# A change to a kernel

A Trainium2 kernel in raw Bass. Each change is traced through the code before it is run; then its result is given, and at the end why.

## The inputs

From the reference program:

~~~python
kernel_name = 'mk_decoder_preln_d1_seqx_r4_0c82c5'
~~~

The reference program's inputs, by name, type and shape:

~~~text
x: float32 [16, 128, 256]
ctx_1024: float32 [16, 128, 256]
mask_1x1xSxS2_bk0: bool [1, 1, 128, 128]
L0_attn_W_Q: float32 [16, 64, 256]
L0_attn_b_Q: float32 [16, 64]
L0_attn_W_K: float32 [16, 64, 256]
L0_attn_b_K: float32 [16, 64]
L0_attn_W_V: float32 [16, 64, 256]
L0_attn_b_V: float32 [16, 64]
L0_attn_W_O: float32 [16, 256, 64]
L0_attn_b_O: float32 [256]
L0_xattn_Wq: float32 [256, 256]
L0_xattn_bq: float32 [256]
L0_xattn_Wk: float32 [256, 256]
L0_xattn_bk: float32 [256]
L0_xattn_Wv: float32 [256, 256]
L0_xattn_bv: float32 [256]
L0_xattn_Wo: float32 [256, 256]
L0_xattn_bo: float32 [256]
L0_ffn_gate_w: float32 [8, 256]
L0_ffn_gate_b: float32 [8]
L0_ffn_rms_w: float32 [8]
L0_ffn_w1: float32 [8, 256, 512]
L0_ffn_b1: float32 [8, 512]
L0_ffn_w2: float32 [8, 512, 256]
L0_ffn_b2: float32 [8, 256]
~~~

## The kernel

This version passes the check below. Parts that the changes do not touch are left out, as marked.

~~~python
from collections import namedtuple
from contextlib import ExitStack
import concourse.bass as bass
from concourse import mybir
F32 = mybir.dt.float32
F32R = mybir.dt.float32r
U8 = mybir.dt.uint8
ALU = mybir.AluOpType
ACT = mybir.ActivationFunctionType
AX = mybir.AxisListType
P = 128
D = 256
KD = D // P
GROUPS = 4
TILES = 4
GT = TILES * P
# ... lines 17 to 21 left out
EXPERTS, HID = 8, 512
MCH = EXPERTS * HID // P
PIECE = 512
N1, N2 = 16, 4
# ... lines 26 to 33 left out
def nth(count, ph, g, i):
    return count.credit + GROUPS * sum(count.per[:ph]) + g * count.per[ph] + i + 1
# ... lines 36 to 47 left out
VJ = Count(0, (16, 2, 0))
VJ_F1 = Count(1, (16, 2, 0))
OPROJ = Count(2, (8, 2, 0))
GRP = Count(0, (1, 1, 1))
# ... lines 52 to 63 left out
def build(nc, x, ctxT, mask, pieces, gateT, biases, rows, out):
    with ExitStack() as ctx:
        def sb(name, shape, dt):
            return ctx.enter_context(nc.sbuf_tensor(name, shape, dt))
        def bank(name):
            return ctx.enter_context(nc.psum_tensor(name, [P, 512], F32))
        def sem(name):
            return ctx.enter_context(nc.semaphore(name))
# ... lines 72 to 81 left out
        V = region(4096).rearrange("p (r t h s c) -> p r t h s c", r=2, t=TILES, h=4, s=2)
        K = region(4096).rearrange("p (r s b h c) -> p r s b h c", r=2, s=2, b=TILES, h=2)
        Q = region(2048).rearrange("p (r s c) -> p r s c", r=2, s=2)
# ... lines 85 to 89 left out
        KP = arena[:, KEYS:KEYS + 2048].rearrange("p (r s c) -> p r s c", r=2, s=2)
        KS = arena[0:96, 4096:12288].rearrange("p (r u h t) -> p r u h t", r=2, u=4, h=2)
        QS = arena[0:96, 12288:16384].rearrange("p (r u t) -> p r u t", r=2, u=4)
        PT = sb("PT", [P, 2, 2, 512], F32R)
        XT = sb("XT", [P, 2, KD, GT], F32R)
        CT = [sb("CT", [P, 2, KD, GT], F32R)[:, :, :, :],
# ... lines 96 to 99 left out
        xs = sb("xs", [P, GROUPS * TILES, D], F32)
        xn = sb("xn", [P, TILES, D], F32)
        craw = sb("craw", [P, KD * GT], F32)
        yo = craw[:, :].rearrange("p (t d) -> p t d", t=TILES)
# ... lines 104 to 106 left out
        rowc = sb("rowc", [P, 2 * D + 2 * EXPERTS], F32)
        b2sum = sb("b2sum", [P, D], F32)
# ... lines 109 to 112 left out
        mhalf = sb("mhalf", [P, TILES], F32)
# ... lines 114 to 116 left out
        st = sb("st", [P, TILES, 6], F32)
        mv = sb("mv", [P, TILES, 2], F32)
        ve = sb("ve", [P, TILES], F32)
        rstd = sb("rstd", [P, TILES], F32)
        lg = sb("lg", [P, 5, TILES * EXPERTS], F32)
        gs = sb("gs", [P, 8, TILES], F32)
        oraw = sb("oraw", [P, 2, 512], F32)
        opart = sb("opart", [P, 512], F32)
        b2raw = sb("b2raw", [EXPERTS, D], F32)
        b2half = sb("b2half", [EXPERTS, 2, D], F32R)
        ones = sb("ones", [P, P], F32R)
        stage = nc.dram_tensor("stage", (2, 2, 2, P, GT), F32, kind="Internal").ap()
# ... lines 129 to 135 stand in the diff
        b2_ps = sem("b2_ps")
        b2_sum = sem("b2_sum")
        ready_b = sem("ready_b")
        c_in = sem("c_in")
# ... lines 140 to 144 left out
        w_split = sem("w_split")
# ... lines 146 to 170 left out
        v_ps = sem("v_ps")
        v_hi = sem("v_hi")
        v_lo = sem("v_lo")
# ... lines 174 to 187 left out
        ln_x = sem("ln_x")
# ... lines 189 to 205 left out
        pe_gate = sem("pe_gate")
        dve_gate = sem("dve_gate")
        pool_gate = sem("pool_gate")
        LGV = 12
# ... lines 210 to 215 stand in the diff
        V1 = ({9: (0, BOTH), 10: (1, BOTH)},
              {12: (0, (0,)), 13: (0, (1,)), 14: (1, (0,)), 15: (1, (1,))})
        XT1 = ((3, 4), (2, 3))
        ALL = tuple(range(TILES))
# ... lines 220 to 222 left out
        NORM_PARTED = {-3: ALL[:2], -2: ALL[2:]}
# ... lines 224 to 226 left out
        def opening(g):
            return isinstance(g, int) and g == 0
        def parted(ph, g):
            return ph == 0 and not opening(g) or ph == 1 and opening(g)
        def tokens_t(ph, g):
            if ph == 0:
                return XT if g % 2 else CT[0]
            return XA if ph == 1 and opening(g) else XT
        def steps(name, ph, g, v, lag=0):
            v -= lag
            ahead = ph == 2 or ph == 1 and g > 0
            if name == "quad":
                q = v - SCORES[ph]
                return [(q,)] if 0 <= q < QUADS else []
# ... lines 241 to 246 stand in the diff
            if name in ("qk_out", "v_out"):
                return [(j,) for j, halves in steps(name.split("_")[0], ph, g, v - 1) if 1 in halves]
            if name == "proj":
                q = v - SCORES[ph]
                if ph == 0:
                    return [(q // 2, (2 * (q % 2), 2 * (q % 2) + 1))] if 0 <= q < QUADS else []
                return {8: [(0, (0, 1))], 9: [(0, (2, 3))], 16: [(1, (0, 1))],
                        17: [(1, (2, 3))]}.get(q, [])
# ... lines 255 to 263 left out
            if parted(ph, g) and name in ("stats", "norm", "aggr"):
                tiles = {"stats": STATS1[1], "norm": NORM_PARTED, "aggr": {AGGR1[1]: None}}[name]
                return [] if v not in tiles else [()] if name == "aggr" else [(tiles[v],)]
            if parted(ph, g) and name[:2] == "xt":
                return []
            if name in ("stats", "norm"):
                tiles = (STATS1 if name == "stats" else NORM1)[ahead]
                return [(tiles[v],)] if v in tiles else []
# ... lines 272 to 281 left out
        def run(order, does, ph, g, earlier, slots=PERIOD, later=()):
# ... lines 283 to 314 left out
        def bank1(g, i):
            return (A0, A1)[(i + (g == 0)) % 2]
        def v2_raw(g, job):
            return bank1(g, 4 + job)[:, :].rearrange("p (u h c) -> p u h c", h=2, c=DH2)
# ... lines 319 to 322 left out
        def weight_ready(eng, j):
            i = WEIGHTS[j]
            if i in BY_DVE:
                eng.wait_ge(w_split, BY_DVE.index(i) + 1)
# ... lines 327 to 346 stand in the diff
             ("v", "v", (0, 0)), ("qk", "qk", (0, 0))),
            (("pv", "quad", (2, 5)), ("scores", "quad", (0, 0)), ("proj", "proj", (4, 6)),
             ("xt1", "xt1", (0, 0)), ("v", "v", (0, 0)), ("qk", "qk", (0, 0)),
             ("xt0", "xt0", (0, 0)), ("transpose", "quad", (1, 3))),
            (("xt1", "xt1", (0, 0)), ("qk", "qk", (0, 0)), ("v", "v", (0, 0)), ("xt0", "xt0", (0, 0))))
        ACT_ORDER = (
            (("probs", "quad", (2, 4)), ("xp", "xp_out", (0, 0)), ("v", "v_out", (0, 0)),
             ("qk", "qk_out", (0, 0)), ("exp", "quad", (0, 1)), ("out", "quad", (2, 5))),
            (("probs", "quad", (2, 4)), ("exp", "quad", (0, 1)), ("out", "quad", (2, 5)),
             ("xt1", "xt1_out", (0, 0)), ("v", "v_out", (0, 0)), ("qk", "qk_out", (0, 0)),
             ("xt0", "xt0_out", (0, 0))),
            (("xt1", "xt1_out", (0, 0)), ("qk", "qk_out", (0, 0)), ("v", "v_out", (0, 0)),
             ("xt0", "xt0_out", (0, 0))))
        DVE_ORDER = (
            (("inverse", "quad", (1, 2)), ("out", "quad", (3, 5)), ("probs", "quad", (2, 4)),
             ("max", "quad", (0, 0)), ("residual", "residual", (4, 6)),
             ("v", "v_out", (0, 0)), ("xp", "xp_out", (0, 0)), ("qk", "qk_out", (0, 0)), ("stats", "stats", (0, 0)),
             ("aggr", "aggr", (0, 0)), ("norm", "norm", (0, 0))),
            (("inverse", "quad", (1, 2)), ("probs", "quad", (2, 4)), ("out", "quad", (3, 5)),
             ("max", "quad", (0, 0)), ("xt1", "xt1_out", (0, 0)), ("v", "v_out", (0, 0)),
             ("qk", "qk_out", (0, 0)), ("xt0", "xt0_out", (0, 0)), ("stats", "stats", (0, 0)),
             ("aggr", "aggr", (0, 0)), ("norm", "norm", (0, 0)), ("residual", "residual", (4, 6))),
            (("xt1", "xt1_out", (0, 0)), ("qk", "qk_out", (0, 0)), ("v", "v_out", (0, 0)),
# ... lines 370 to 377 left out
             ("ctx", "ctx", (0, 0))),
            (("aggr", "aggr", (0, 0)),))
        block = ctx.enter_context(nc.Block())
# ... lines 381 to 391 stand in the diff
                weight_ready(sp, j - 4)
                sp.dma_start(wst[:, j % 4, :], pieces[w_piece(j)]).then_inc(w_in[j % 4], 16)
                if 6 <= j < 5 + GROUPS:
                    tokens(j - 5)
                if j == 10:
                    context(0)
            def experts(g):
                for j in range(4):
                    if isinstance(g, int):
                        weight_ready(sp, N1 + N2 - 4 + j)
                    else:
                        sp.wait_ge(e_split, g * 4 + j - 3)
                    sp.dma_start(wst[:, j, :], pieces[N1 + N2 + g * 4 + j]).then_inc(w_in[j], 16)
            def stack_free(g, r):
                if opening(g):
                    sp.wait_ge(k_zero, 2 * r + 2)
                    if r:
                        sp.wait_ge(oproj, nth(OPROJ, 0, GROUPS - 1, CHUNKS1 - 1))
                    else:
                        sp.wait_ge(qk_ps, nth(QK, 0, GROUPS - 1, 15))
                else:
                    sp.wait_ge(scores_ps, nth(SLOT, 1, g, 8 * r + 7 - QUADS))
            def stack_keys(g, r):
                sp.wait_ge(qk_lo, nth(QK_F1, 1, g, CROSS.index((r, 1))))
                if g > 0:
                    sp.wait_ge(kq_in[r], KQ_IN * g)
                for s in range(2):
                    sp.dma_start(stage[r, 0, s], KP[:, r, s, :].bitcast(F32)).then_inc(k_staged, 16)
                stack_free(g, r)
                sp.wait_ge(k_staged, STAGED * (2 * g + r + 1))
# ... lines 422 to 426 left out
            def stack_queries(g, r):
                sp.wait_ge(qk_lo, nth(QK_F1, 1, g, CROSS.index((r, 0))))
                if g > 0:
                    sp.wait_ge(kq_in[r], KQ_IN * g)
                for s in range(2):
                    sp.dma_start(stage[r, 1, s], Q[:, r, s, :].bitcast(F32)).then_inc(q_staged, 16)
                stack_free(g, r)
                sp.wait_ge(q_staged, STAGED * (2 * g + r + 1))
# ... lines 435 to 437 left out
            for g in range(GROUPS):
                if g + 1 < GROUPS:
                    sp.wait_ge(c_lo, nth(CTX, 1, g, 0))
# ... lines 441 to 446 left out
            with sp.Fori(0, GROUPS) as g:
                sp.wait_ge(fin, g + 1)
                sp.dma_start(out[g], yo).then_inc(out_dma, 16)
            sp.wait_ge(out_dma, GROUPS * 16)
        @block.tensor
        def _(pe):
            def three(acc, lhs, rhs, first=True, last=True, shared=False):
                for i, (a, b) in enumerate(((0, 0), (0, 1), (1, 0))):
                    mm = pe.matmul(acc, lhs[a], rhs[b], start=first and i == 0,
                                   stop=last and i == 2, skip_group_check=shared)
                return mm
# ... lines 458 to 462 left out
            def bank_free(g, i):
                if g > 0 and i == 0:
                    pe.wait_ge(v_lo, nth(VJ_F1, 1, g - 1, g == 1))
                elif g == 0 and i == 0:
                    pe.wait_ge(v_lo, nth(VJ_F1, 0, GROUPS - 1, 15))
# ... lines 468 to 474 left out
            def project_qk(ph, g, job, halves):
                if ph == 0:
                    c, is_k = job // 2, (job + 1) % 2
                    i, col, src, bank = 4 * (c // 2) + is_k, (c % 2) * P, tokens_t(ph, g), bank_qk(ph, g, job)
                    if not (opening(g) and job in (0, 1, 3)):
                        pe.wait_ge(qk_lo, nth(QK_F1, ph, g, job - 2 if opening(g) and job == 2 else job - 1))
                    if job == 0:
                        if opening(g):
                            keep_busy(5)
                        tokens_done(ph, g, KD - 1)
                else:
                    c, is_k = CROSS[job]
                    i, col, src, bank = N1 + is_k, c * P, CT[g % 2] if is_k else tokens_t(1, g), bank1(g, job)
                    if 0 in halves:
# ... lines 489 to 491 left out
                    else:
                        tokens_done(1, g, halves[-1])
                weight_ready(pe, w_order(i) - 1)
                for k in halves:
                    mm = three(bank[:, :], [piece(i, s, k, col, col + P) for s in (0, 1)],
                               [src[:, s, k, :] for s in (0, 1)], k == 0, k == KD - 1)
                if 1 in halves:
# ... lines 499 to 522 stand in the diff
                if 1 in halves:
                    mm.then_inc(v_ps, 1)
            def scores(ph, g, n):
                c = n // 2
# ... lines 527 to 530 left out
                if ph == 1 and n == 0 and opening(g):
# ... lines 532 to 538 left out
                for j in range(2):
                    b = 2 * (n % 2) + j
                    acc, at = S[n % 2][:, 256 * j:256 * (j + 1)], slice(b * P, (b + 1) * P)
                    if ph == 0:
                        r = c % 2
                        mm = three(acc, [Q[:, r, s, at] for s in (0, 1)],
                                   [K[:, r, s, b, :, :].rearrange("p h c -> p (h c)") for s in (0, 1)])
                    else:
                        r, u = c // 4, c % 4
                        mm = pe.matmul(acc.rearrange("p (h c) -> p h c", h=2), QS[:, r, u, at],
                                       KS[:, r, u, :, at], start=False, stop=True, skip_group_check=True)
                mm.then_inc(scores_ps, 1)
# ... lines 551 to 558 stand in the diff
                mm.then_inc(pt_ps, 1)
            def probs_v(ph, g, n):
                c = n // 2
                pe.wait_ge(pt_lo, nth(SLOT_F1, ph, g, n))
                if ph == 0 or n % 2 == 0:
                    pe.wait_ge(o_sum, nth(OUT_F1, ph, g, (n if ph == 0 else n // 2) - 1))
                if ph == 0:
                    cp = c // 2
                    if n % 4 < 2:
                        pe.wait_ge(v_lo, nth(VJ_F1, ph, g, 4 * cp + 2 * (n % 2) + 1))
                    for u in range(4):
                        b, h = 2 * (n % 2) + u // 2, u % 2
                        v4 = V[:, cp % 2, b, 2 * (c % 2) + h, :, :]
                        pe.matmul(O[:, u * P:(u + 1) * P], v4.rearrange("p s c -> p (s c)"),
                                  PT[:, n % 2, 0, u * P:(u + 1) * P], start=True, stop=False,
                                  skip_group_check=True)
                        mm = pe.matmul(O[0:DH1, u * P:(u + 1) * P], v4[:, 0, :],
                                       PT[:, n % 2, 1, u * P:(u + 1) * P], start=False, stop=True,
                                       skip_group_check=True)
                else:
                    if n < 2:
                        pe.wait_ge(v_lo, nth(VJ_F1, ph, g, n))
                    for u in range(4):
                        b, h = 2 * (n % 2) + u // 2, u % 2
                        mm = three(O[0:32, b * P:(b + 1) * P],
# ... lines 584 to 586 left out
                mm.then_inc(pv_ps, 1)
            def project_out(ph, g, c, tiles):
                chunks = CHUNKS1 if ph == 0 else 2
                if ph == 0:
                    pe.wait_ge(o_lo, nth(SPLIT_F2, ph, g, 2 * c + tiles[0] // 2))
                    i, k = 4 * (c // 2) + 3, c % 2
                else:
                    pe.wait_ge(o_lo, nth(SPLIT_F2, ph, g, c))
                    i, k = N1 + 3, c
                if c == 0:
                    if ph == 0 and opening(g):
# ... lines 598 to 600 left out
                for t in tiles:
                    mm = three(Y[t // 2][:, (t % 2) * D:(t % 2 + 1) * D],
                               [AT[:, c % 2, s, t * P:(t + 1) * P] for s in (0, 1)],
                               [piece(i, s, k, 0, D) for s in (0, 1)],
                               c == 0 and t % 2 == 0, c == chunks - 1, True)
# ... lines 606 to 616 stand in the diff
            def transpose_part(ph, g, i):
                pe.wait_ge(ln_x, nth(GRP, ph, g, 0))
                pe.wait_ge(v_lo, nth(VJ_F1, 0, g - 1 if ph == 0 else GROUPS - 1, 10 + i))
                pe.wait_ge(xp_lo, xpe(ph, g, i - 1))
                for j in range(2):
                    t, k = i // 2 * 2 + j, i % 2
                    mm = pe.transpose(A1[:, D + j * P:D + (j + 1) * P], xn[:, t, k * P:(k + 1) * P],
                                      ident[:, :])
                mm.then_inc(xp_ps, 1)
            def transpose_group(ph, g, k):
                if ph == 0 and opening(g):
                    free = (None, None)
                elif ph == 1 and g > 0:
                    free = ((v_lo, nth(VJ_F1, 1, g - 1, g > 1)), (qk_lo, nth(QK_F1, 1, g, 0)))
                else:
                    free = ((v_lo, nth(VJ_F1, ph, g, -1)), (qk_lo, nth(QK_F1, ph, g, -1)))
                transpose_tokens(ph, g, (A1, A0), free, (k,))
            def keep_busy(count):
                for _ in range(count):
# ... lines 636 to 642 stand in the diff
                    mm.then_inc(b2_ps, 1)
            pe.wait_ge(warm, 1)
            keep_busy(20)
            pe.wait_ge(ready, 2)
            def up(g, m):
# ... lines 648 to 651 left out
                for k in range(KD):
                    mm = three(H[m % 4][:, :], [arena[:, m * 2 * PIECE + s * PIECE + k * P:
# ... lines 654 to 656 left out
                mm.then_inc(f1_ps, 1)
            def down(g, m):
# ... lines 659 to 661 left out
                for t in range(TILES):
                    mm = three(Y[t // 2][:, (t % 2) * D:(t % 2 + 1) * D],
                               [PT[:, m % 2, s, t * P:(t + 1) * P] for s in (0, 1)],
                               [piece(m, s, 1, 0, D) for s in (0, 1)],
                               m == 0 and t % 2 == 0, m == MCH - 1, True)
                mm.then_inc(f2_ps, 1)
            def logits(g):
                pe.wait_ge(xt_lo, xte(2, g, KD - 1))
                for t in range(TILES):
                    for i, (k, s) in enumerate(((0, 0), (0, 1), (1, 0), (1, 1))):
                        mm = pe.matmul(T[:, t * 2 * EXPERTS:(t + 1) * 2 * EXPERTS],
# ... lines 673 to 675 left out
                mm.then_inc(lg_ps, 1)
# ... lines 677 to 686 left out
            attentions(pe, PE_ORDER, {
                "slot": between_slots,
                "scores": scores, "transpose": transpose_probs, "pv": probs_v, "proj": project_out,
                "qk": project_qk, "v": project_v,
# ... lines 691 to 693 left out
            def experts(g):
                first = isinstance(g, int) and g == 0
                last = isinstance(g, int) and g == GROUPS - 1
                lag = 4 if first else 2
                for m in range(5 if first else 0, MCH + lag):
                    if m == MCH - 1 and not last:
                        transpose_tokens(2, g + 1, (T, O), ((lg_v, g * LGV + 1), None))
                    if m < MCH:
                        up(g, m)
                    if m == 1 and not first:
                        logits(g)
                    if m == 5 and first:
                        down(g, 0)
                    if m >= lag:
                        down(g, m - lag)
            experts(0)
            with pe.Fori(1, GROUPS - 1) as g:
                experts(g)
# ... lines 712 to 717 stand in the diff
            at = 2 * D + 2 * EXPERTS
            act.dma_start(b2raw[:, :], rows[0:1, at:at + EXPERTS * D].rearrange("o (e d) -> (o e) d", e=EXPERTS)
                          ).then_inc(b2_in, 16)
            act.dma_start(msk[:, :], mask).then_inc(b_in, 16)
            act.dma_start(gst[:, :], gateT).then_inc(b_in, 16)
            def tokens_hi(ph, g, banks, halves=range(KD)):
                for k in halves:
                    act.wait_ge(xt_ps, xte(ph, g, k))
                    act.activation(tokens_t(ph, g)[:, 0, k, :], banks[k][:, :], ACT.Copy).then_inc(xt_hi, 1)
            def part_hi(ph, g, i):
                cols, k = slice(i // 2 * D, i // 2 * D + D), i % 2
                act.wait_ge(xp_ps, xpe(ph, g, i))
                act.wait_ge(v_ps, nth(VJ, 0, g - 1 if ph == 0 else GROUPS - 1, 11 + i))
                if ph == 0 and g >= 2:
                    act.wait_ge(qk_ps, nth(QK, 0, g - 2, 15))
                    act.wait_ge(v_ps, nth(VJ, 0, g - 2, 15))
                if ph == 1:
                    act.wait_ge(qk_ps, nth(QK, 0, GROUPS - 1, 11))
                act.activation(tokens_t(ph, g)[:, 0, k, cols], A1[:, D:2 * D], ACT.Copy).then_inc(xp_hi, 1)
            def weight_hi(i):
                j = w_order(i) - 1
                act.wait_ge(w_in[j % 4], 16 * (j // 4 + 1))
                scale = (DH1 ** -0.5 if i < N1 and i % 4 == 0 else DH2 ** -0.5 if i == N1 else 1.0)
                act.activation(arena[:, i * 2 * PIECE:i * 2 * PIECE + PIECE], wst[:, j % 4, :], ACT.Copy,
                               scale=scale).then_inc(w_hi, 1)
            def qk_evac(ph, g, job):
                if ph == 0:
                    c, is_k, bank = job // 2, (job + 1) % 2, bank_qk(ph, g, job)
                else:
                    (c, is_k), bank = CROSS[job], bank1(g, job)
                if ph == 0 and job == 0 and opening(g):
# ... lines 749 to 753 left out
                if not is_k:
                    col = (BQ1 if ph == 0 else BQ2) + c
                    last = act.activation(Q[:, c % 2, 0, :], bank[:, :], ACT.Identity,
                                          bias=bias[:, col:col + 1])
                elif ph == 0:
                    for h in range(2):
                        rows_ = slice(h * DH1, (h + 1) * DH1)
                        last = act.activation(K[rows_, c % 2, 0, :, h, :],
                                              bank[rows_, :].rearrange("p (b c) -> p b c", b=TILES),
                                              ACT.Identity, bias=bias[rows_, BK1 + c:BK1 + c + 1])
                        if h == 0:
                            last.then_inc(k_half, 1)
                else:
                    last = act.activation(KP[:, c, 0, :], bank[:, :], ACT.Identity,
# ... lines 768 to 779 stand in the diff
                        act.wait_ge(v_zero, 4 + 2 * g)
                    else:
                        act.wait_ge(pv_ps, nth(SLOT_F2, ph, g - 2, QUADS - 1))
                    act.activation(v2(g, 0, job), v2_raw(g, job), ACT.Copy).then_inc(v_hi, 1)
            def xt_evac(ph, g, k):
                tokens_hi(ph, g, (A1, A0), (k,))
            def exp_probs(ph, g, n):
                act.wait_ge(maxed, nth(SLOT, ph, g, n))
                act.wait_ge(pt_ps, nth(SLOT_F4, ph, g, n - 4))
                for u in range(4):
                    last = act.activation(probs[:, n % 4, u * P:(u + 1) * P],
                                          S[n % 2][:, u * P:(u + 1) * P], ACT.Exp,
                                          bias=nm[:, n % 4, u:u + 1], accum_out=rsum[:, n % 4, u:u + 1])
                last.then_inc(exped, 1)
            def probs_hi(ph, g, n):
                act.wait_ge(pt_ps, nth(SLOT_F4, ph, g, n))
                act.wait_ge(pv_ps, nth(SLOT_F2, ph, g, n - 2))
                act.activation(PT[:, n % 2, 0, :], T[:, :], ACT.Copy).then_inc(pt_hi, 1)
            def out_first(ph, g, n):
                c = n // 2
                if ph == 0:
                    act.wait_ge(pv_ps, nth(SLOT_F2, ph, g, n))
                    act.activation(opart[DH1:P, :], O[DH1:P, :], ACT.Copy).then_inc(o_part, 1)
                elif n % 4 == 3:
# ... lines 804 to 806 left out
                    act.activation(oraw[at:at + 32, r, :], O[0:32, :], ACT.Identity,
                                   bias=bias[0:32, BV2 + c:BV2 + c + 1]).then_inc(o_sum, 1)
            def expert_hi(m):
                at = m * 2 * PIECE
                act.wait_ge(w_in[m % 4], 16 * ((N1 + N2 + m) // 4 + 1))
# ... lines 812 to 817 left out
            def weights(ph, g, n):
# ... lines 819 to 824 left out
                        act.wait_ge(pv_ps, nth(SLOT_F2, 1, GROUPS - 2, QUADS - 1))
                    if m == 4:
                        act.wait_ge(scores_ps, nth(SLOT, 1, GROUPS - 1, QUADS - 1))
                    expert_hi(m)
# ... lines 829 to 835 stand in the diff
                        act.activation(gate[:, :, 0, :], gst[:, :].rearrange("p (k e) -> p k e", k=KD),
                                       ACT.Copy).then_inc(g_hi, 1)
            attentions(act, ACT_ORDER, {
                "exp": exp_probs, "probs": probs_hi, "out": out_first, "qk": qk_evac, "v": v_evac,
# ... lines 840 to 842 left out
            def experts(g):
                last = isinstance(g, int) and g == GROUPS - 1
                for m in range(MCH):
                    if not (isinstance(g, int) and g == 0 and m in GELU_AHEAD):
# ... lines 847 to 850 left out
                    if isinstance(g, int) and g == 0 and m + LEAD < MCH:
# ... lines 852 to 855 left out
                if not last:
                    tokens_hi(2, g + 1, (T, O))
# ... lines 858 to 862 left out
        def _(dve):
            def sub_lo(out_, src, hi, sem_):
                dve.tensor_tensor(out_, src, hi.bitcast(F32), ALU.subtract).then_inc(sem_, 1)
            def ln_stats(ph, g, t):
                tile_ = (g * TILES + t)
                dve.bn_stats(st[:, t, :], xs[:, tile_, :] if isinstance(tile_, int) else
                             xs[:, bass.ds(tile_, 1), :].rearrange("p a d -> p (a d)")
                             ).then_inc(ln_stat, 1)
            def ln_finish(ph, g):
                dve.wait_ge(ln_stat, nth(LNST, ph, g, TILES - 1))
                dve.sem_inc(dve_gate, 1)
                for t in range(TILES):
                    last = dve.bn_aggr(mv[:, t, :], st[:, t, :])
                last.then_inc(ln_aggr, 1)
                dve.wait_ge(ln_aggr, nth(GRP, ph, g, 0))
                dve.tensor_scalar(ve[:, :], mv[:, :, 1], LN_EPS, None, ALU.add).then_inc(ln_var, 1)
            def ln_apply(ph, g, tiles):
                dve.wait_ge(ln_rstd, nth(GRP, ph, g, 0))
                if ph == 0 and g > 1 or ph == 1 and g < 2:
                    dve.wait_ge(xp_ps, xpe(ph, g, -1) if parted(ph, g) else xpe(1, 0, 3))
                elif not (ph == 0 and g == 0):
                    dve.wait_ge(xt_ps, xte(0, 0, KD - 1) if ph == 0 else xte(ph, g, -1))
                for t in tiles:
                    tile_ = g * TILES + t
                    src = xs[:, tile_, :] if isinstance(tile_, int) else \
# ... lines 888 to 893 stand in the diff
                for k in halves:
                    dve.wait_ge(xt_hi, xte(ph, g, k))
                    to = tokens_t(ph, g)
                    last = dve.tensor_tensor(to[:, 1, k, :], banks[k][:, :], to[:, 0, k, :].bitcast(F32),
                                             ALU.subtract)
                    last.then_inc(xt_lo, 1)
            def part_lo(ph, g, i):
                cols, k, to = slice(i // 2 * D, i // 2 * D + D), i % 2, tokens_t(ph, g)
                dve.wait_ge(xp_hi, xpe(ph, g, i))
                sub_lo(to[:, 1, k, cols], A1[:, D:2 * D], to[:, 0, k, cols], xp_lo)
            def weight_lo(i):
                dve.wait_ge(w_hi, w_order(i))
                scale = (DH1 ** -0.5 if i < N1 and i % 4 == 0 else DH2 ** -0.5 if i == N1 else 1.0)
# ... lines 907 to 911 left out
            def qk_low(ph, g, job):
                if ph == 0:
                    c, is_k, bank = job // 2, (job + 1) % 2, bank_qk(ph, g, job)
                else:
                    (c, is_k), bank = CROSS[job], bank1(g, job)
# ... lines 917 to 920 left out
                if not is_k:
                    col = (BQ1 if ph == 0 else BQ2) + c
                    last = dve.scalar_tensor_tensor(Q[:, c % 2, 1, :], bank[:, :], bias[:, col:col + 1],
                                                    Q[:, c % 2, 0, :].bitcast(F32), ALU.add, ALU.subtract)
                elif ph == 0:
                    for h in range(2):
# ... lines 927 to 929 left out
                        last = dve.scalar_tensor_tensor(
                            K[rows_, c % 2, 1, :, h, :],
                            bank[rows_, :].rearrange("p (b c) -> p b c", b=TILES),
                            bias[rows_, BK1 + c:BK1 + c + 1],
                            K[rows_, c % 2, 0, :, h, :].bitcast(F32), ALU.add, ALU.subtract)
                else:
                    last = dve.scalar_tensor_tensor(KP[:, c, 1, :], bank[:, :], bias[:, BK2 + c:BK2 + c + 1],
# ... lines 937 to 946 stand in the diff
            def constants():
                dve.wait_ge(b_in, 64)
                dve.wait_ge(ready, 2)
# ... lines 950 to 960 left out
            def probs_low(ph, g, n):
                dve.wait_ge(pt_hi, nth(SLOT, ph, g, n))
                sub_lo(PT[:, n % 2, 1, :], T[:, :], PT[:, n % 2, 0, :], pt_lo)
            def out_sum(ph, g, n):
                c = n // 2
                if ph == 0:
                    dve.wait_ge(o_part, nth(PART, ph, g, n))
                    dve.wait_ge(o_lo, nth(SPLIT_F2, ph, g, n - 2))
                    o4 = O[0:DH1, :].rearrange("p (b h c) -> p b h c", b=2, h=2)
                    p4 = opart[DH1:P, :].rearrange("p (b h c) -> p b h c", b=2, h=2)
                    for h in range(2):
                        last = dve.scalar_tensor_tensor(
# ... lines 973 to 975 left out
                    last.then_inc(o_sum, 1)
                elif n % 4 == 1:
# ... lines 978 to 980 left out
                    dve.tensor_scalar(oraw[at:at + 32, r, :], O[0:32, :], bias[0:32, BV2 + c:BV2 + c + 1],
                                      None, ALU.add).then_inc(o_sum, 1)
            def add_residual(ph, g):
                dve.wait_ge(oproj, nth(OPROJ, ph, g, OPROJ.per[ph] - 1))
                for j in range(2):
                    at = g * TILES + 2 * j
                    dst = xs[:, bass.ds(at, 2), :] if not isinstance(at, int) else xs[:, at:at + 2, :]
                    last = dve.tensor_tensor(dst, Y[j][:, :].rearrange("p (t d) -> p t d", t=2), dst,
# ... lines 989 to 1001 stand in the diff
            def hidden_lo(g, m):
                dve.wait_ge(h_hi, nth(MSTEP, 2, g, m))
                sub_lo(PT[:, m % 2, 1, :], probs[:, m % 4, :], PT[:, m % 2, 0, :], h_lo)
            def expert_lo(m):
                at = m * 2 * PIECE
                dve.wait_ge(e_hi, m + 1)
                sub_lo(arena[:, at + PIECE:at + 2 * PIECE], wst[:, m % 4, :], arena[:, at:at + PIECE],
                       e_split)
            def weights(ph, g, n):
# ... lines 1011 to 1015 left out
                if ph == 0:
                    for i in LOW_BY_DVE.get((g, n), ()):
                        weight_lo(i)
                if ph == 0 and opening(g):
                    if n == 12:
                        constants()
                    if n == 15:
                        dve.wait_ge(g_hi, 1)
                        sub_lo(gate[:, :, 1, :], gst[:, :].rearrange("p (k e) -> p k e", k=KD),
                               gate[:, :, 0, :], g_split)
            attentions(dve, DVE_ORDER, {
                "max": row_max, "inverse": row_inverse, "probs": probs_low, "out": out_sum,
                "qk": qk_low, "v": v_low, "residual": add_residual, "stats": stats,
# ... lines 1029 to 1083 left out
            def finish(g):
# ... lines 1085 to 1089 left out
                for j in range(2):
                    last = dve.tensor_tensor(yo[:, 2 * j:2 * j + 2, :],
                                             Y[j][:, :].rearrange("p (t d) -> p t d", t=2),
                                             b2sum[:, :].unsqueeze(1).to_broadcast([P, 2, D]), ALU.add)
                last.then_inc(y_read, 1)
                dve.wait_ge(y_read, nth(GRP_F1, 2, g, 0))
                dve.wait_ge(ng_done, g + 1)
                for t in range(TILES):
                    at = g * TILES + t
                    src = xs[:, at, :] if isinstance(at, int) else \
                        xs[:, bass.ds(at, 1), :].rearrange("p a d -> p (a d)")
                    last = dve.scalar_tensor_tensor(yo[:, t, :], yo[:, t, :], gs[:, 7, t:t + 1], src,
                                                    ALU.mult, ALU.add)
                last.then_inc(fin, 1)
            def experts(g):
                last = isinstance(g, int) and g == GROUPS - 1
                for m in range(MCH):
# ... lines 1107 to 1114 left out
                    if not last:
                        if 20 <= m < 24:
                            if m == 20:
                                dve.wait_ge(x_ready, nth(GRP, 1, g + 1, 0))
# ... lines 1119 to 1132 left out
        def _(pool):
# ... lines 1134 to 1154 left out
            def inv_sqrt(ph, g):
                if ph == 0 and isinstance(g, int) and g == 0:
                    pool.wait_ge(ready_v, 1)
                pool.wait_ge(ln_var, nth(GRP, ph, g, 0))
# ... lines 1159 to 1168 left out
            def out_hi(ph, g, n):
                if ph == 0 or n % 8 == 7:
                    i, to, raw = out_split(ph, g, n)
# ... lines 1172 to 1175 left out
                    pool.tensor_copy(to[:, 0, :], raw).then_inc(o_hi, 1)
            def out_low(ph, g, n):
                if ph == 0 or n % 8 == 7:
                    i, to, raw = out_split(ph, g, n)
# ... lines 1180 to 1192 left out
            def split_context(ph, g, to, part):
# ... lines 1194 to 1196 left out
                if part == 0:
                    pool.wait_ge(c_in, nth(CTX, 1, to, 0) * 16)
                    if to == 0:
                        pool.wait_ge(qk_ps, nth(QK, 0, GROUPS - 2, 15))
                        pool.wait_ge(v_ps, nth(VJ, 0, GROUPS - 2, 15))
                    if to == 1:
                        pool.wait_ge(scores_ps, nth(SLOT, 0, GROUPS - 1, QUADS - 1))
                    if to > 1:
                        pool.wait_ge(qk_ps, nth(QK, 1, to - 2, 3))
                        pool.wait_ge(v_ps, nth(VJ, 1, to - 2, 1))
# ... lines 1207 to 1211 left out
                if part == 2:
                    pool.wait_ge(c_hi, nth(CTX, 1, to, 0))
# ... lines 1214 to 1257 left out
def kernel(**inputs):
# ... lines 1259 to 1262 left out
    def halves(w):
# ... lines 1264 to 1267 left out
    first = np.stack([wq, wk, wv, wo], axis=1).reshape(N1, P, PIECE)
# ... lines 1269 to 1296 left out
~~~

## The check

Each version is built for the chip and then run in the instruction-level simulator with its race detector on. The run must end, and the outputs must be finite and agree with the reference within bounds. A version can fail by a data race, a semaphore race, a deadlock, NaN or inf, wrong values, a read of memory that it has not written, or a refusal by the build. The simulator fills memory that was never written with NaN and refuses most reads of bytes that still belong to an earlier tile. The race detector takes semaphore waits and drains, with what follows from them, as order. Queue order serves between TensorE's matmuls and transposes, except in the row-tile case below; on another engine it does not order a compute instruction's write after an earlier compute instruction's read, whatever the distance. It also counts as data races, when nothing orders them, two engines on one PSUM bank and 32-partition quadrant, reads included; two matmuls from different row tiles of one tiling mode into one bank and quadrant; and two Pool instructions in which different Q7 cores both read or both write the same 16 partitions, the cores being counted from each operand's start partition. A wait on an engine's compute instruction covers its earlier compute instructions. Most reads of SBUF or PSUM bytes last written under another tensor's name are refused, padding included.

## Change 1, to the kernel above

~~~diff
--- before.py
+++ after.py
@@ -129,7 +129,9 @@
         A0, A1, S0, S1, T, O, Y0, Y1 = (bank(n) for n in ("A0", "A1", "S0", "S1", "T", "O", "Y0", "Y1"))
         S, Y = (S0, S1), (Y0, Y1)
         H = (A0, A1, S0, S1)
-        x_in = [sem("x_in0"), sem("x_in")]
+        x_tile = [sem(f"x_tile{t}") for t in range(TILES)]
+        x_in = sem("x_in")
+        ln_tile = sem("ln_tile")
         b_in = sem("b_in")
         b2_in = sem("b2_in")
         b2_split = sem("b2_split")
@@ -210,6 +212,8 @@
         XT_AT = 3
         SCORES = (7, 11)
         BOTH = (0, 1)
+        QK_OPEN = {4: (0, 1), 7: (2, 3)}
+        V_OPEN = {4: (0,), 5: (1,), 7: (2, 3)}
         QK1 = ({5: (0, BOTH), 6: (1, BOTH), 7: (2, BOTH), 8: (3, BOTH)},
                {0: (0, (0,)), 1: (0, (1,)), 4: (1, (0,)), 5: (1, (1,)),
                 6: (2, (0,)), 7: (2, (1,)), 8: (3, (0,)), 11: (3, (1,))})
@@ -241,6 +245,9 @@
             if name in ("qk", "v"):
                 if ph == 0:
                     j = v - XT_AT - 1
+                    if opening(g) and v < 8:
+                        jobs = (QK_OPEN if name == "qk" else V_OPEN).get(v, ())
+                        return [(i, BOTH) for i in jobs]
                     return [(j, BOTH)] if 0 <= j < 16 else []
                 jobs = (QK1 if name == "qk" else V1)[g > 0]
                 return [jobs[v]] if v in jobs else []
@@ -327,20 +334,22 @@
             else:
                 eng.wait_ge(w_low, BY_POOL.index(i) + 1)
         def weight_slots(g, n):
-            return {(0, 0): (1,), (0, 1): (0,), (0, 2): (2,), (0, 4): (4,), (0, 5): (5, 6), (0, 6): (8, 3),
-                    (0, 7): (9, 10), (0, 8): (7,), (0, 9): (12,), (0, 10): (13,), (0, 11): (14,),
-                    (0, 12): (11,), (0, 14): (15,), (1, 4): (16,), (1, 6): (17,), (1, 8): (18,),
+            return {(0, 0): (1,), (0, 1): (0,), (0, 2): (2,), (0, 4): (5, 6), (0, 6): (4,),
+                    (0, 8): (3, 9), (0, 9): (10,), (0, 10): (8, 7), (0, 11): (13,), (0, 12): (14,),
+                    (0, 13): (12,), (0, 14): (11,), (1, 2): (15,), (1, 4): (16,), (1, 6): (17,), (1, 8): (18,),
                     (1, 10): (19,)}.get((g, n), ())
         WEIGHTS = [i for g in range(2) for n in range(PERIOD) for i in weight_slots(g, n)]
-        LOW_BY_DVE = {(0, 0): (1,), (0, 2): (0, 2), (0, 5): (4,), (0, 7): (8,), (0, 10): (12,), (1, 5): (16,)}
+        LOW_BY_DVE = {(0, 0): (1,), (0, 4): (0, 2), (0, 7): (4,), (0, 11): (8,), (0, 14): (12,), (1, 5): (16,)}
         BY_DVE = [i for slot in LOW_BY_DVE.values() for i in slot]
         BY_POOL = [i for i in WEIGHTS if i not in BY_DVE]
         def bank_qk(ph, g, job):
             if ph == 0:
                 return {1: S1, 3: Y1}.get(job, A0) if opening(g) else A0
             return bank1(g, job)
-        def bank_v(g, job):
-            return {1: O, 2: T}.get(job, A1) if opening(g) else A1
+        def acc_v(g, job):
+            if opening(g) and job == 1:
+                return O[:, 0:D]
+            return A1[:, D:2 * D] if opening(g) and job == 3 else A1[:, 0:D]
         PE_ORDER = (
             (("scores", "quad", (0, 0)), ("proj", "proj", (4, 6)),
              ("pv", "quad", (2, 5)), ("transpose", "quad", (1, 3)), ("xp", "xp", (0, 0)),
@@ -381,11 +390,12 @@
         @block.sync
         def _(sp):
             def tokens(g):
-                sp.dma_start(xs[:, TILES * g:TILES * (g + 1), :], x[g]).then_inc(x_in[g > 0], 16)
+                sp.dma_start(xs[:, TILES * g:TILES * (g + 1), :], x[g]).then_inc(x_in, 16)
             def context(g):
                 sp.dma_start(craw[:, :].rearrange("p (k t) -> p k t", k=KD),
                              ctxT[g]).then_inc(c_in, 16)
-            tokens(0)
+            for t in range(2):
+                sp.dma_start(xs[:, t:t + 1, :], x[0][:, t:t + 1, :]).then_inc(x_tile[t], 16)
             for i in range(4):
                 sp.dma_start(wst[:, i, :], pieces[w_piece(i)]).then_inc(w_in[i], 16)
             for j in range(4, N1 + N2):
@@ -499,24 +509,26 @@
                     mm.then_inc(qk_ps, 1)
             def project_v(ph, g, job, halves):
                 if ph == 0:
-                    if not (opening(g) and job < 3):
-                        pe.wait_ge(v_lo, nth(VJ_F1, ph, g, 0 if opening(g) and job == 3 else job - 1))
+                    if opening(g) and job == 2:
+                        pe.wait_ge(v_lo, nth(VJ_F1, ph, g, 0))
+                    elif not (opening(g) and job < 4):
+                        pe.wait_ge(v_lo, nth(VJ_F1, ph, g, job - 1))
                     if job == 0:
                         tokens_done(ph, g, KD - 1)
                     if job == 15:
                         pe.wait_ge(xp_lo, xpe(0, g + 1, 3))
-                    i, src, bank = 4 * (job // 4) + 2, tokens_t(ph, g), bank_v(g, job)
-                    tiles = [(job % 4, 0)]
+                    i, src = 4 * (job // 4) + 2, tokens_t(ph, g)
+                    tiles = [(job % 4, acc_v(g, job))]
                 else:
                     if 0 in halves:
                         bank_free(g, 4 + job)
                     pe.wait_ge(c_lo, nth(CTX, 1, g, 0))
-                    i, src, bank = N1 + 2, CT[g % 2], bank1(g, 4 + job)
-                    tiles = [(2 * job + h, h * D) for h in halves]
+                    i, src = N1 + 2, CT[g % 2]
+                    tiles = [(2 * job + h, bank1(g, 4 + job)[:, h * D:(h + 1) * D]) for h in halves]
                 weight_ready(pe, w_order(i) - 1)
-                for t, to in tiles:
+                for t, acc in tiles:
                     for k in range(KD):
-                        mm = three(bank[:, to:to + D],
+                        mm = three(acc,
                                    [src[:, s, k, t * P:(t + 1) * P] for s in (0, 1)],
                                    [piece(i, s, k, 0, D) for s in (0, 1)],
                                    k == 0, k == KD - 1)
@@ -551,8 +563,6 @@
             def transpose_probs(ph, g, n):
                 pe.wait_ge(normed, nth(SLOT, ph, g, n))
                 pe.wait_ge(pt_lo, nth(SLOT_F1, ph, g, n - 1))
-                if ph == 0 and opening(g) and n == 0:
-                    pe.wait_ge(v_lo, nth(VJ_F1, ph, g, 2))
                 for u in range(4):
                     mm = pe.transpose(T[:, u * P:(u + 1) * P], probs[:, n % 4, u * P:(u + 1) * P],
                                       ident[:, :])
@@ -606,11 +616,18 @@
                 if tiles[-1] == TILES - 1:
                     mm.then_inc(oproj, 1)
             def transpose_tokens(ph, g, banks, free, halves=range(KD)):
-                pe.wait_ge(ln_x, nth(GRP, ph, g, 0))
+                by_tile = ph == 0 and opening(g)
+                if not by_tile:
+                    pe.wait_ge(ln_x, nth(GRP, ph, g, 0))
                 for k in halves:
                     if free[k]:
                         pe.wait_ge(*free[k])
                     for t in range(TILES):
+                        if by_tile and k == 0:
+                            if t < TILES - 1:
+                                pe.wait_ge(ln_tile, t + 1)
+                            else:
+                                pe.wait_ge(ln_x, nth(GRP, ph, g, 0))
                         mm = pe.transpose(banks[k][:, t * P:(t + 1) * P], xn[:, t, k * P:(k + 1) * P],
                                           ident[:, :])
                     mm.then_inc(xt_ps, 1)
@@ -636,7 +653,7 @@
                     pe.matmul(S0[:, :].rearrange("p (u c) -> p u c", u=4), ones[:, :],
                               ones[:, :].unsqueeze(1).to_broadcast([P, 4, P]), start=True, stop=True)
             def sum_b2(ph, g, n):
-                if ph == 0 and opening(g) and n == 5:
+                if ph == 0 and opening(g) and n == 8:
                     pe.wait_ge(b2_split, 2)
                     for i in range(2):
                         mm = pe.matmul(Y0[:, 0:D], ones[0:EXPERTS, :], b2half[:, i, :], start=i == 0, stop=i == 1)
@@ -712,6 +729,8 @@
             experts(GROUPS - 1)
         @block.scalar
         def _(act):
+            for t in range(2, TILES):
+                act.dma_start(xs[:, t:t + 1, :], x[0][:, t:t + 1, :]).then_inc(x_tile[t], 16)
             act.dma_start(bias[:, :], biases).then_inc(b_in, 16)
             act.dma_start(rowc[:, :], rows[0:1, 0:2 * D + 2 * EXPERTS].to_broadcast(
                 [P, 2 * D + 2 * EXPERTS])).then_inc(b_in, 16)
@@ -768,12 +787,12 @@
                                           bias=bias[:, BK2 + c:BK2 + c + 1])
                 last.then_inc(qk_hi, 1)
             def v_evac(ph, g, job):
-                act.wait_ge(v_ps, nth(VJ, ph, g, job))
+                act.wait_ge(v_ps, nth(VJ, ph, g, 3 if ph == 0 and opening(g) and job == 2 else job))
                 if ph == 0:
                     cp, t = job // 4, job % 4
                     if t == 0 and (cp > 1 or not opening(g)):
                         act.wait_ge(pv_ps, nth(SLOT_F2, ph, g, 4 * (cp - 1) - 1))
-                    act.activation(V[:, cp % 2, t, :, 0, :], bank_v(g, job)[:, 0:256].rearrange("p (h c) -> p h c", h=4),
+                    act.activation(V[:, cp % 2, t, :, 0, :], acc_v(g, job).rearrange("p (h c) -> p h c", h=4),
                                    ACT.Copy).then_inc(v_hi, 1)
                 else:
                     if g < 2:
@@ -829,7 +848,7 @@
                 if ph == 0:
                     for i in weight_slots(g, n):
                         weight_hi(i)
-                    if opening(g) and n == 6:
+                    if opening(g) and n == 9:
                         act.wait_ge(b2_ps, 1)
                         act.activation(b2sum[:, :], Y0[:, 0:D], ACT.Copy).then_inc(b2_sum, 1)
                     if opening(g) and n == 15:
@@ -888,6 +907,8 @@
                         xs[:, bass.ds(tile_, 1), :].rearrange("p a d -> p (a d)")
                     last = dve.tensor_scalar(xn[:, t, :], src, mv[:, t, 0:1], rstd[:, t:t + 1],
                                              ALU.subtract, ALU.mult)
+                    if ph == 0 and opening(g) and t < TILES - 1:
+                        last.then_inc(ln_tile, 1)
                 if tiles[-1] == TILES - 1:
                     last.then_inc(ln_x, 1)
             def tokens_lo(ph, g, banks, halves=range(KD)):
@@ -937,10 +958,10 @@
                                                     KP[:, c, 0, :].bitcast(F32), ALU.add, ALU.subtract)
                 last.then_inc(qk_lo, 1)
             def v_low(ph, g, job):
-                dve.wait_ge(v_hi, nth(VJ, ph, g, job))
+                dve.wait_ge(v_hi, nth(VJ, ph, g, 3 if ph == 0 and opening(g) and job == 2 else job))
                 if ph == 0:
                     r, t = job // 4 % 2, job % 4
-                    sub_lo(V[:, r, t, :, 1, :], bank_v(g, job)[:, 0:256].rearrange("p (h c) -> p h c", h=4),
+                    sub_lo(V[:, r, t, :, 1, :], acc_v(g, job).rearrange("p (h c) -> p h c", h=4),
                            V[:, r, t, :, 0, :], v_lo)
                 else:
                     sub_lo(v2(g, 1, job), v2_raw(g, job), v2(g, 0, job), v_lo)
@@ -989,13 +1010,15 @@
                                              ALU.add)
                 last.then_inc(y_read, 1)
             def stats(ph, g, tiles):
-                if ph == 0:
-                    dve.wait_ge(x_in[not (isinstance(g, int) and g == 0)],
-                                16 if isinstance(g, int) and g == 0 else (GROUPS - 1) * 16)
-                else:
+                first = ph == 0 and opening(g)
+                if ph == 0 and not first:
+                    dve.wait_ge(x_in, (GROUPS - 1) * 16)
+                elif ph > 0:
                     dve.wait_ge(x_ready, nth(GRP, ph - 1, g, 0))
                     dve.sem_inc(dve_gate, 1)
                 for t in tiles:
+                    if first:
+                        dve.wait_ge(x_tile[t], 16)
                     ln_stats(ph, g, t)
             def xt_low(ph, g, k):
                 tokens_lo(ph, g, (A1, A0), (k,))
~~~

### Trace

1. The hunks in order.
 - Semaphores: list `x_in` becomes `x_tile[0..3]` plus one `x_in`; `ln_tile` is new (net +3).
 - `QK_OPEN`, `V_OPEN` and `steps`: jobs 0 to 3 of group 0, phase 0 move to slots 4, 5 and 7.
 - `weight_slots` and `LOW_BY_DVE` are reordered; `bank_v` becomes `acc_v` (A1 low half, O low half, A1 high half).
 - SP loads x tiles 0 and 1; ACT loads 2 and 3.
 - `project_v`, `v_evac` and `v_low` get new waits and accumulators; `transpose_probs` loses a `v_lo` wait.
 - `transpose_tokens` waits per tile; `ln_apply` increments `ln_tile`; `stats` waits per tile.
 - `sum_b2` moves from slot 5 to 8, its ACT copy from 6 to 9.

2. Token loads. `xs[:, t:t+1, :]` is filled for t = 0, 1 by SP and t = 2, 3 by ACT, each with its own semaphore at 16. The shapes agree with the old `x[0]` into `xs[:, 0:4, :]`. `stats` does `dve.wait_ge(x_tile[t], 16)` before each `ln_stats(ph, g, t)`. The Trainium skill's DMA page says only the full 16 means that all data has landed, and asks for one semaphore per transfer in flight; both hold. Later DVE reads follow the same engine's waits.

3. Later groups: `tokens(1..3)` put 48 on `x_in`, and the wait is `(GROUPS - 1) * 16` = 48. Only the full sum is awaited, so no partial mix can meet it. The `dve_gate` increment stays in the `ph > 0` branch, as it was in the old else.

4. `ln_tile`. In the opening, t = 0, 1, 2 each increment it on their own `tensor_scalar`, and t = 3 increments `ln_x`; each instruction carries one increment. PE at k = 0 waits 1, 2, 3, then `ln_x` = 1. Could k = 1 read a tile not written? It follows the k = 0 waits on PE, and k = 0 comes first. DVE writes tile 1 of `xn` while PE reads tile 0, which are separate bytes.

5. Job slots. Slot 4: qk 0, 1 and v 0. Slot 5: v 1. Slot 7: qk 2, 3 and v 2, 3. Slot 8 falls through to `j = v - 4` = 4, so no job is lost or doubled. The outputs follow one slot later: slot 5 (qk 0, 1; v 0), slot 6 (v 1), slot 8 (both 2 and 3), slot 9 (job 4). The order stays 0, 1, 2, 3, so `nth` still matches.

6. qk banks. Jobs 0 to 3 use A0, S1, A0, Y1. Jobs 0 and 1 run after `tokens_done(ph, g, KD - 1)`, so A0 has been read out. Job 2 waits `qk_lo` for job 0, with DVE coming after ACT there. Scores n = 0 at slot 7 takes S0 and n = 1 at slot 8 takes S1; the head of `scores` is left out, but its operands Q and K for c = 0 come from jobs 0 and 1, whose low parts are made at slot 5. Job 3 on Y1 has no wait, and nothing printed uses Y1 before it. Job 4 waits for job 3.

7. v banks. Job 0 uses A1[0:256] after the token low part. Job 1 uses O. Job 2 waits `nth(VJ_F1, 0, 0, 0)` = 2, that is the credit plus job 0, so A1 has been read. Job 3 follows on PE into A1[256:512].
 Would ACT read job 2 while PE writes job 3 in the same bank? `v_evac` for job 2 waits index 3, `v_ps` = 4, so both are finished. Would DVE read job 2 while ACT reads job 3? `v_low` for job 2 waits `v_hi` = 4, after ACT's second copy. Job 4 waits `v_lo` = 5, after job 3's low part. Job 3's `start=True` clears the bank's bits, but job 2's group is closed and its data stays, as the PSUM page of the Trainium skill says. This closes.

8. O and T. `probs_v` n = 0 at slot 9 waits `v_lo` for index 1 (value 3), so O is free. T no longer carries job 2, so the wait removed from `transpose_probs` had only that purpose; the other waits there remain.

9. Does waiting for the pair deadlock? PE slot 7 needs `v_lo` = 2 and `qk_lo` of job 0, both from DVE slot 5. ACT slot 8 needs PE slot 7. DVE slot 8 runs `max` before `v_low`, and its `v_low` needs the ACT `v_evac` that precedes `exp` in ACT order. PE slot 8 then needs DVE slot 8. No backward edge appears.

10. Weights. WEIGHTS reads 1, 0, 2, 5, 6, 4, 3, 9, 10, 8, 7, 13, 14, 12, 11, 15, 16 to 19: 20 entries, each once. BY_DVE is 1, 0, 2, 4, 8, 12, 16, in DVE's execution order. ACT makes the high parts at slots 0, 1, 2, 6, 10, 13 and (1,4); DVE makes the low parts at 0, 4, 4, 7, 11, 14 and (1,5), each later.

11. Weight uses on PE. Slot 4 needs 1, 0, 2, all split by DVE by slot 4 and not dependent on PE jobs of that slot. Slot 8 needs 5 and 6 (ACT slot 4, then Pool), slot 9 needs 4 (DVE slot 7), slot 11 needs 3 (ACT slot 8), slots 12 and 13 need 9, 10 and 8, slot 15 needs 7 (ACT slot 10). Job 12 at group 1 slot 0 needs 13 and 14; job 13 needs 12 (DVE slot 14); output chunk 4 needs 11 (slot 14); chunk 6 at (1,7) needs 15 (ACT (1,2)).

12. Staging recycling. SP load j waits for weight j-4. Load 5 (weight 4) waits for weight 0, DVE slot 4, and ACT wants it at slot 6. Load 9 (weight 8) waits for weight 4, DVE slot 7, wanted at slot 10. Load 13 (weight 12) waits for 8, DVE slot 11, wanted at 13. The tightest Pool link is load 10 (weight 7), waiting for weight 3: ACT slot 8 to ACT slot 10. Pool's weight loop is left out; nothing printed makes Pool's part for weight 3 need ACT slot 10. Load 4 (weight 6) waits for weight 1, DVE slot 0.

13. b2. PE writes Y0 at slot 8, ACT copies it at slot 9, and the first output projection on Y0 is at slot 11. The `b2_split` wait only moves later. The lines guarding the projection's first use (598 to 600) are left out; ACT slot 9 still precedes it in the schedule, so a wait there closes without a cycle.

14. Operands: `acc_v` gives 256 columns, which divide into h = 4, fp32 in PSUM, within one bank. No tile grows, and three more semaphores are few against the 256 on the core, of which some are reserved; the total cannot be formed from the printed lines.

15. No fault was met. The riskiest new access is job 3's write in A1 beside job 2's readout, closed by the `v_ps` and `v_hi` waits on index 3. What remains is the unseen Pool order around weight 3. The forecast is that the version passes.

Verdict before the run: it passes the check (chance of passing: 86 in 100).

### Result

The version passed the check. It also gave the right result on a Trainium2 chip.

## Why change 1 passed

A near version failed with a data race:

~~~text
PsumBankConflict: PSUM bank conflict (core 0): PE WRITE(A1) and the earlier Activation READ(A1) both use PSUM bank 1, partitions 0-31, and nothing orders them: the earlier instruction is Activation instruction #18 and engine PE is only synchronized with Activation instructions through #17.
Prior Instruction I-7843 : ACT Activation wait:S[v_ps]>=1 out=[dt.float32r@arena_set+20480:[[32768, 128], [128, 4], [1, 64]]] in=[dt.float32@A1_set:[[512, 128], [1, 256]], 0, 1, 0] func=ActivationFunctionType.Copy  update:S[v_hi]++1
[cut]
~~~

From that version to this one:

~~~diff
--- before.py
+++ after.py
@@ -511,5 +511,5 @@
                 if ph == 0:
                     if opening(g) and job == 2:
-                        pe.wait_ge(v_lo, nth(VJ, ph, g, 0))
+                        pe.wait_ge(v_lo, nth(VJ_F1, ph, g, 0))
                     elif not (opening(g) and job < 4):
                         pe.wait_ge(v_lo, nth(VJ_F1, ph, g, job - 1))
~~~

Job 2 of `project_v` in the opening group writes A1[0:256], which job 0 filled and ACT and DVE read out. Queue order on PE does not order a PE write after another engine's reads. The line that does is `pe.wait_ge(v_lo, nth(VJ_F1, ph, g, 0))`. The declarations are `VJ = Count(0, ...)` and `VJ_F1 = Count(1, ...)`, so this waits for 2: the one credit plus job 0's `v_low`. `v_low` itself follows `v_hi`, hence ACT's copy.

In the near version the count was `VJ`, giving 1, which the credit alone meets. Its message shows this: the earlier Activation READ of A1 carries `wait:S[v_ps]>=1`, so it is job 0's evacuation, and PE was synchronized with Activation only through the instruction before it. The pending PE write is most likely job 2.

The second risk is job 3 in A1[256:512] beside job 2's readout. Both readers of job 2 wait on index 3, `v_ps` = 4 and `v_hi` = 4, and job 4 waits `v_lo` = 5. The deciding rule comes from the message and the PSUM page of the Trainium skill: two engines on one bank and quadrant need order, whatever the columns.

The trace in hindsight. The forecast was right, and step 7 decided it: it counted job 2's wait as 2, "that is the credit plus job 0", which the near version confirms as the guard. The A1 sharing in step 7 and the reuse of O and T in step 8 are settled for the check by the pass, as is the weight order in steps 10 to 12.

Step 1 is false in "(net +3)" and step 14 in "three more semaphores": two are removed (`x_in0`, `x_in`) and six added (four `x_tile`, `x_in`, `ln_tile`), a net of four. The verdict does not depend on it.

Steps 6, 12 and 13 partly rested on left-out lines: the bodies of `tokens_done` and `scores`, Pool's weight loop, and the guards of the first projection.

To carry over. When a PSUM bank is reused for a later job, evaluate the guarding wait with its credit: the wait needs the credit on top of the number of jobs that must be finished (here 1 + 1 = 2 for job 0), or, as here, the credit alone satisfies the wait for job 0.
